# A change to a kernel

A Trainium2 kernel in Tile for eight cores. Each change is traced through the code before it is run; then its result is given, and at the end why.

## The inputs

From the reference program:

~~~python
kernel_name = 'mk_conv_seq_d2_conv_nhwc96_6575f0'
~~~

The reference program's inputs, by name, type and shape, before any split over the cores:

~~~text
x: bfloat16 [4, 128, 96, 96]
L0_conv_g_w: bfloat16 [64, 128]
L0_conv_g_b: bfloat16 [64]
L0_conv_theta_w: bfloat16 [64, 128]
L0_conv_theta_b: bfloat16 [64]
L0_conv_phi_w: bfloat16 [64, 128]
L0_conv_phi_b: bfloat16 [64]
L0_conv_W_w: bfloat16 [128, 64]
L0_conv_W_b: bfloat16 [128]
L0_conv_bn_gamma: bfloat16 [128]
L0_conv_bn_beta: bfloat16 [128]
L0_conv_bn_mean: bfloat16 [128]
L0_conv_bn_var: bfloat16 [128]
L1_conv_g_w: bfloat16 [64, 128]
L1_conv_g_b: bfloat16 [64]
L1_conv_theta_w: bfloat16 [64, 128]
L1_conv_theta_b: bfloat16 [64]
L1_conv_phi_w: bfloat16 [64, 128]
L1_conv_phi_b: bfloat16 [64]
L1_conv_W_w: bfloat16 [128, 64]
L1_conv_W_b: bfloat16 [128]
L1_conv_bn_gamma: bfloat16 [128]
L1_conv_bn_beta: bfloat16 [128]
L1_conv_bn_mean: bfloat16 [128]
L1_conv_bn_var: bfloat16 [128]
~~~

## The kernel

This version passes the check below.

~~~python
import concourse.bass as bass
import concourse.tile as tile
from concourse import mybir
from concourse.libnrt import (
    PhysicalAddress,
    get_dma_mask_from_physical,
    logical_to_physical_core_id,
)
from concourse.masks import make_identity
BF16 = mybir.dt.bfloat16
F32 = mybir.dt.float32
ALU = mybir.AluOpType
AX = mybir.AxisListType
ACTF = mybir.ActivationFunctionType
ENG = mybir.EngineType
C, CI, H, W = 128, 64, 96, 96
HQ = 48 * 96
SHIFT = 32.0
GW = 66
PIECES = [[0, 1, 2], [3, 4], [5, 6, 7, 8]]
PIECE_OF = {t: k for k, ts in enumerate(PIECES) for t in ts}
PIECE_W = [len(t) * (128 + GW) for t in PIECES]
HALF = [0, 0, 1, 0, 1, 0, 1, 0, 1]
CHUNKS = [[(512 * c, 512) for c in range(9)], [(512 * c, 512) for c in range(8)] + [(4096, 384), (4480, 128)]]
def input_shard_spec():
    return {}
def half_of(side, t):
    return 1 if (side == 1 and t == 0) else HALF[t]
def make_groups():
    seq = [(0, 0, 0, 0), (0, 1, 0, 0), (0, 0, 0, 1), (0, 0, 0, 2), (0, 1, 0, 1), (0, 1, 0, 2)]
    def add(l, chs, side, tiles):
        for ch in chs:
            seq.extend((l, ch, side, t) for t in tiles)
    for pr in ((3, 4), (5, 6), (7, 8)):
        add(0, (0, 1), 0, pr)
    add(0, (0, 1), 1, (0, 1, 2))
    for pr in ((3, 4), (5, 6), (7, 8)):
        add(0, (0, 1), 1, pr)
    def full(l, ch):
        add(l, (ch,), 0, range(1, 9))
        seq.extend([(l, ch, 0, 0), (l, ch, 1, 0)])
        add(l, (ch,), 1, range(1, 9))
    for ch in range(2, 9):
        full(0, ch)
    for ch in (0, 1):
        add(1, (ch,), 0, (1, 2, 3, 4, 0))
        add(1, (ch,), 1, (0, 1, 2, 3, 4))
    add(1, (0, 1), 0, range(5, 9))
    add(1, (0, 1), 1, range(5, 9))
    for ch in range(2, 8):
        full(1, ch)
    groups = [[[seq[0]]]]
    rest = seq[1:]
    groups += [[[v] for v in rest[i:i + 2]] for i in range(0, len(rest), 2)]
    for ch in (8, 9):
        lo = [(1, ch, 0, t) for t in (0, 1, 3, 5, 7)] + [(1, ch, 1, t) for t in (1, 3, 5, 7)]
        hi = [(1, ch, 1, t) for t in (0, 2, 4, 6, 8)] + [(1, ch, 0, t) for t in (2, 4, 6, 8)]
        per = 512 // CHUNKS[1][ch][1]
        groups += [[lo[j:j + per], hi[j:j + per]] for j in range(0, 9, per)]
    return groups
def kernel(tc, ins, outs):
    nc = tc.nc
    out = outs[0]
    x_in = ins["x"]
    all8 = [list(range(8))]
    with (
        tc.sbuf_pool(name="const", bufs=1) as cp,
        tc.sbuf_pool(name="work", bufs=2) as wp,
        tc.sbuf_pool(name="pp", bufs=22) as pp,
        tc.psum_pool(name="ps_s", bufs=2) as ps_s,
        tc.psum_pool(name="ps_acc", bufs=1) as ps_acc,
        tc.psum_pool(name="ps_m", bufs=2) as ps_m,
    ):
        xs = cp.tile([C, HQ], BF16, name="xs")
        ov = cp.tile([C, 8, HQ], BF16, name="ov")
        th = cp.tile([128, HQ], BF16, name="th")
        own = [[cp.tile([128, PIECE_W[k]], BF16, name=f"own{l}_{k}") for k in range(3)] for l in range(2)]
        rcv = [[cp.tile([128, PIECE_W[k]], BF16, name=f"rcv{l}_{k}") for k in range(3)] for l in range(2)]
        rca = [cp.tile([128, 128], BF16, name=f"rca{l}") for l in range(2)]
        phc = [[[cp.tile([128, len(PIECES[k]) * 128], BF16, name=f"phc{l}_{s}_{k}") for k in range(3)] for s in range(2)] for l in range(2)]
        rcps = cp.tile([128, 2, 10, 4], F32, name="rcps")
        negc = cp.tile([128, 1], F32, name="negc")
        warm = cp.tile([128, 1], F32, name="warm")
        ident = cp.tile([128, 128], BF16, name="ident")
        aa = [cp.tile([128, 128], BF16, name=f"aa{l}") for l in range(2)]
        zz = cp.tile([128, 512], BF16, name="zz")
        mhalf = cp.tile([128, 2], F32, name="mhalf")
        veps = cp.tile([128, 2], F32, name="veps")
        rstd = cp.tile([128, 2], F32, name="rstd")
        mean = [cp.tile([128, 1], F32, name=f"mean{l}") for l in range(2)]
        prm = []
        for l in range(2):
            prm.append({
                "tp": cp.tile([128, 128], BF16, name=f"tp{l}"),
                "gw": cp.tile([64, 128], BF16, name=f"gw{l}"),
                "tb": cp.tile([128, 1], BF16, name=f"tb{l}"),
                "ww": cp.tile([128, 64], BF16, name=f"ww{l}"),
                "gb": cp.tile([64, 1], BF16, name=f"gb{l}"),
                "bn": cp.tile([128, 5], BF16, name=f"bn{l}"),
                "wt": cp.tile([128, 384], BF16, name=f"wt{l}"),
                "tbf": cp.tile([128, 1], F32, name=f"tbf{l}"),
                "inv": cp.tile([128, 1], F32, name=f"inv{l}"),
                "wsc": cp.tile([128, 64], BF16, name=f"wsc{l}"),
                "wT": cp.tile([64, 128], BF16, name=f"wT{l}"),
                "dlt": cp.tile([128, 1], F32, name=f"dlt{l}"),
                "beff": cp.tile([128, 1], F32, name=f"beff{l}"),
            })
        def wload(eng, l):
            g = lambda n: ins[f"L{l}_conv_{n}"][:]
            eng.dma_start(out=prm[l]["tp"][0:64, :], in_=g("theta_w"))
            eng.dma_start(out=prm[l]["tp"][64:128, :], in_=g("phi_w"))
            eng.dma_start(out=prm[l]["gw"][:], in_=g("g_w"))
        def bload(eng, l):
            g = lambda n: ins[f"L{l}_conv_{n}"][:]
            for h in range(2):
                eng.dma_start(out=prm[l]["tb"][h * 64:(h + 1) * 64, :], in_=g("theta_b")[:, None])
        def eload(eng, l):
            g = lambda n: ins[f"L{l}_conv_{n}"][:]
            eng.dma_start(out=prm[l]["ww"][:], in_=g("W_w"))
            eng.dma_start(out=prm[l]["gb"][:], in_=g("g_b")[:, None])
            for j, nm in enumerate(["W_b", "bn_gamma", "bn_beta", "bn_mean", "bn_var"]):
                eng.dma_start(out=prm[l]["bn"][:, j:j + 1], in_=g(nm)[:, None])
        nc.vector.memset(zz[:], 0.0)
        g0 = lambda nm: ins[f"L0_conv_{nm}"][:]
        nc.gpsimd.dma_start(out=prm[0]["gw"][:], in_=g0("g_w"))
        make_identity(nc, ident[:])
        nc.scalar.dma_start(out=prm[0]["tp"][64:128, :], in_=g0("phi_w"))
        with tc.manual_schedule(engines={ENG.SP}):
            nc.sync.dma_start(out=prm[0]["tp"][0:64, :], in_=g0("theta_w"))
            for k in range(3):
                for arm in tc.SwitchCoreId([ENG.SP], n=128):
                    r = arm.logical % 8
                    src = x_in[r // 2, :, (r % 2) * 48 + 16 * k:(r % 2) * 48 + 16 * k + 16, :].rearrange("c h w -> c (h w)")
                    nc.sync.dma_start(out=xs[:, k * 1536:(k + 1) * 1536], in_=src)
                if k == 0:
                    bload(nc.sync, 0)
            eload(nc.sync, 0)
            wload(nc.sync, 1)
            bload(nc.sync, 1)
            eload(nc.sync, 1)
        nc.vector.memset(negc[:], -SHIFT)
        nc.vector.memset(rcps[:], 1.0)
        for l in range(2):
            for k in range(3):
                nc.gpsimd.memset(own[l][k][:, len(PIECES[k]) * 128:], 1.0)
        nc.gpsimd.memset(mhalf[:], -0.5)
        def m_tile(shape, dt, name):
            return ps_m.tile(shape, dt, name=name, tag="m")
        def prep_weights(l):
            d = prm[l]
            pt = m_tile([128, 192], BF16, "pt")
            nc.tensor.transpose(pt[:, 0:128], d["tp"][:], ident[:])
            nc.tensor.transpose(pt[:, 128:192], d["gw"][:], ident[0:64, 0:64])
            nc.vector.tensor_copy(d["wt"][:, 0:128], pt[:, 64:192])
            dup = lambda v: v.unsqueeze(1).to_broadcast([128, 2, 64])
            nc.vector.tensor_copy(d["wt"][:, 128:256].rearrange("p (a b) -> p a b", a=2), dup(pt[:, 64:128]))
            nc.vector.tensor_copy(d["wt"][:, 256:384].rearrange("p (a b) -> p a b", a=2), dup(pt[:, 0:64]))
            nc.vector.tensor_copy(d["tbf"][:], d["tb"][:])
        def prep_rstd():
            for l in range(2):
                nc.vector.tensor_scalar(out=veps[:, l:l + 1], in0=prm[l]["bn"][:, 4:5], scalar1=1e-5, scalar2=None, op0=ALU.add)
            nc.gpsimd.tensor_tensor(out=rstd[:], in0=veps[:], in1=mhalf[:], op=ALU.pow)
        def prep_bn(l):
            d = prm[l]
            bn = d["bn"]
            nc.vector.tensor_mul(d["inv"][:], rstd[:, l:l + 1], bn[:, 1:2])
            nc.vector.tensor_scalar(out=d["wsc"][:], in0=d["ww"][:], scalar1=d["inv"][:, 0:1], scalar2=None, op0=ALU.mult)
            nc.vector.tensor_sub(d["dlt"][:], bn[:, 0:1], bn[:, 3:4])
            nc.vector.scalar_tensor_tensor(out=d["beff"][:], in0=d["dlt"][:], scalar=d["inv"][:, 0:1], in1=bn[:, 2:3], op0=ALU.mult, op1=ALU.add)
            pw = m_tile([64, 128], BF16, "pw")
            nc.tensor.transpose(pw[:], d["wsc"][:], ident[:])
            nc.vector.tensor_copy(d["wT"][:], pw[:])
        def prep_bn2(l):
            d = prm[l]
            pb = m_tile([128, 1], F32, "pb")
            nc.tensor.matmul(pb[:], lhsT=d["wT"][:], rhs=d["gb"][:], start=True, stop=True)
            nc.vector.tensor_add(d["beff"][:], d["beff"][:], pb[:])
        def theta_mm(l, ch, ps):
            nc.tensor.matmul(ps, lhsT=prm[l]["wt"][:, 256:384], rhs=xs[:, ch * 512:(ch + 1) * 512], start=True, stop=True)
        def theta(l, ch):
            pth = m_tile([128, 512], F32, "pth")
            theta_mm(l, ch, pth[:])
            nc.vector.tensor_scalar(out=th[:, ch * 512:(ch + 1) * 512], in0=pth[:], scalar1=prm[l]["tbf"][:, 0:1], scalar2=None, op0=ALU.add)
        def pcol(t):
            k = PIECE_OF[t]
            return k, PIECES[k].index(t)
        def pool2(dst, ps):
            nc.vector.tensor_reduce(
                out=dst.rearrange("p (r j) -> p r j", j=16),
                in_=ps.rearrange("p (r a j b) -> p r j a b", a=2, b=2, j=16),
                axis=AX.XY, op=ALU.max)
        def conv_mm(l, t, ps, w0):
            rb, cg = divmod(t, 3)
            xt = xs[:].rearrange("c (h w) -> c h w", w=W)[:, rb * 16:(rb + 1) * 16, cg * 32:(cg + 1) * 32]
            nc.tensor.matmul(ps, lhsT=prm[l]["wt"][:, w0:w0 + 128], rhs=xt, start=True, stop=True)
        def conv_pool(l, t, ps):
            k, j = pcol(t)
            pool2(own[l][k][:, j * 128:(j + 1) * 128], ps)
        def conv(l, t, ps):
            conv_mm(l, t, ps, HALF[t] * 64)
            conv_pool(l, t, ps)
        def conv_a(l, ps):
            conv_mm(l, 0, ps, 128)
            conv_a_pool(l, ps)
        def conv_a_pool(l, ps):
            pool2(aa[l][:], ps)
            nc.vector.tensor_reduce(out=mean[l][:], in_=aa[l][:], axis=AX.X, op=ALU.add)
            sub(l, phc[l][0][0][0:64, 0:128], aa[l][0:64, :], 0, 64)
        def sub(l, dst, src, p0=0, p1=128):
            nc.vector.tensor_scalar(out=dst, in0=src, scalar1=128.0, scalar2=mean[l][p0:p1, 0:1], op0=ALU.mult, op1=ALU.subtract)
        def center(l, t0, t1):
            k, j0 = pcol(t0)
            _, j1 = pcol(t1)
            sl = slice(j0 * 128, (j1 + 1) * 128)
            sub(l, phc[l][0][k][:, sl], own[l][k][:, sl])
        def g_transpose(l, k, act=False):
            nt = len(PIECES[k])
            pgt = m_tile([128, nt, 64], F32, "pgt")
            for j, t in enumerate(PIECES[k]):
                gs = slice(64 - HALF[t] * 64, 128 - HALF[t] * 64)
                nc.tensor.matmul(pgt[:, j, :], lhsT=own[l][k][:, j * 128:(j + 1) * 128], rhs=ident[:, gs], start=True, stop=True)
            off = nt * 128
            gv = own[l][k][:, off:off + nt * GW].rearrange("p (n e) -> p n e", e=GW)
            if act:
                nc.scalar.activation(gv[:, :, 0:64], pgt[:], ACTF.Copy)
            else:
                nc.vector.tensor_copy(gv[:, :, 0:64], pgt[:])
        def gsl(l, side, t):
            k, j = pcol(t)
            off = len(PIECES[k]) * 128 + j * GW
            return (own if side == 0 else rcv)[l][k][:, off:off + 65]
        def phl(l, side, t):
            k, j = pcol(t)
            h = half_of(side, t)
            return phc[l][side][k][h * 64:(h + 1) * 64, j * 128:(j + 1) * 128]
        shared = [r[:] for rr in rcv for r in rr] + [r[:] for r in rca] + [ov[:]]
        with tc.collective(replica_groups=all8, shared_outs=shared, sems=16) as cc:
            def pair_mask(ps):
                return get_dma_mask_from_physical(ps, ps ^ 1)
            pair_bits = bin(get_dma_mask_from_physical(0, 1)).count("1")
            def exchange(l, k):
                sem = cc.sems[l * 3 + k]
                for arm in tc.SwitchCoreId([ENG.Pool], n=128):
                    ps = arm.pa.phys
                    pa = PhysicalAddress.from_phys(ps ^ 1)
                    kw = dict(remote_sem=sem, pid=pa.pnc, routing_id=pa.rid, dma_engine_mask=pair_mask(ps))
                    cc.remote_dma(rcv[l][k][:], own[l][k][:], **kw)
                    if k == 0:
                        cc.remote_dma(rca[l][64:128, :], own[l][0][0:64, 0:128], **kw)
            def receive(l, k):
                sem = cc.sems[l * 3 + k]
                acq = [rcv[l][k][:]] + ([rca[l][64:128, :]] if k == 0 else [])
                cc.wait_inc(sem, pair_bits * len(acq), acquire=acq)
                nt = len(PIECES[k])
                if k == 0:
                    sub(l, phc[l][1][0][64:128, 0:128], rca[l][64:128, :], 64, 128)
                c0 = 128 if k == 0 else 0
                sub(l, phc[l][1][k][:, c0:nt * 128], rcv[l][k][:, c0:nt * 128])
            def send_out(ch):
                sem = cc.sems[6 + ch]
                q0, qn = CHUNKS[1][ch]
                sl = slice(q0, q0 + qn)
                dst = out.rearrange("b c (t h) w -> c b t (h w)", t=2)
                src = ov[:].rearrange("p (b t) q -> p b t q", t=2)
                last = ch == 9
                for arm in tc.SwitchCoreId([ENG.Pool, ENG.SP] + [ENG.Activation] * last, n=256):
                    lg = arm.logical
                    base = lg - lg % 8
                    r = lg % 8
                    nid = arm.node_id_4 & 1
                    phys = [logical_to_physical_core_id(base + q, nid, trn_type="TRN2") for q in range(8)]
                    if r == 0:
                        tot = sum(bin(get_dma_mask_from_physical(phys[q], phys[0])).count("1") for q in range(1, 8))
                        cc.wait_inc(sem, tot, acquire=[ov[:, 1:8, sl]])
                        for t in range(2):
                            eng = nc.scalar if last and t else nc.sync
                            eng.dma_start(out=dst[:, :, t, sl], in_=src[:, :, t, sl])
                    else:
                        pa = PhysicalAddress.from_phys(phys[0])
                        cc.remote_dma(ov[:, r, sl], ov[:, 0, sl], remote_sem=sem, pid=pa.pnc, routing_id=pa.rid,
                                      dma_engine_mask=get_dma_mask_from_physical(phys[r], phys[0]))
            groups = make_groups()
            n = len(groups)
            s_ps, p_sb = {}, {}
            received = set()
            total = {}
            for g in groups:
                for b in g:
                    for v in b:
                        total[v[:2]] = total.get(v[:2], 0) + 1
            def ensure(i):
                if i >= n:
                    return
                for b in groups[i]:
                    for (l, ch, side, t) in b:
                        key = (l, PIECE_OF[t])
                        if side == 1 and key not in received:
                            received.add(key)
                            receive(*key)
            def width(g):
                return len(g[0]) * CHUNKS[g[0][0][0]][g[0][0][1]][1]
            def qk(i):
                g = groups[i]
                nb = 2
                s = ps_s.tile([128, nb, 512], F32, name=f"s{nb}", tag=f"s{nb}")
                s_ps[i] = s
                cols = max(len(b) for b in g)
                for c in range(cols):
                    for j, b in enumerate(g):
                        if c >= len(b):
                            continue
                        l, ch, side, t = b[c]
                        q0, qn = CHUNKS[l][ch]
                        h = half_of(side, t)
                        nc.tensor.matmul(s[:, j, c * qn:(c + 1) * qn], lhsT=phl(l, side, t),
                                         rhs=th[h * 64:(h + 1) * 64, q0:q0 + qn], start=True, stop=True)
            pvq = []
            def ex(i):
                g = groups[i]
                nb = 2
                w = width(g)
                p = pp.tile([128, nb, 512], BF16, name=f"p{nb}", tag=f"p{nb}")
                nc.scalar.activation(p[:, 0:len(g), 0:w], s_ps.pop(i)[:, 0:len(g), 0:w], ACTF.Exp, bias=-SHIFT, scale=1.0 / 128)
                for j, b in enumerate(g):
                    for c, v in enumerate(b):
                        pvq.append((v, p, j, c))
            accs, done, ys = {}, {}, {}
            tasks = []
            def pv(entry):
                (l, ch, side, t), p, j, c = entry
                q0, qn = CHUNKS[l][ch]
                key = (l, ch)
                if key not in accs:
                    accs[key] = [ps_acc.tile([128, 4, 65], F32, name=f"acc{h}", tag=f"acc{h}") for h in range(2)]
                    done[key] = 0
                acc = accs[key]
                k = done[key]
                done[key] += 1
                g1 = gsl(l, side, t)
                for qt in range(qn // 128):
                    for h in range(2):
                        nc.tensor.matmul(acc[h][:, qt, :], lhsT=p[h * 64:(h + 1) * 64, j, c * qn + qt * 128:c * qn + (qt + 1) * 128],
                                         rhs=g1[h * 64:(h + 1) * 64, :],
                                         start=(k == 0 and qt == 0), stop=(done[key] == total[key]),
                                         skip_group_check=True)
                return done[key] == total[key]
            def norm(l, ch):
                a0, a1 = accs[(l, ch)]
                nq = CHUNKS[l][ch][1] // 128
                t0 = wp.tile([128, 4, 65], F32, name="t0", tag="t0")
                nc.vector.tensor_copy(t0[:, 0:nq, :], a0[:, 0:nq, :])
                nc.vector.tensor_add(t0[:, 0:nq, :], t0[:, 0:nq, :], a1[:, 0:nq, :])
                r = rcps[:, l, ch, 0:nq]
                nc.vector.reciprocal(r, t0[:, 0:nq, 64])
                y = wp.tile([128, 4, 64], BF16, name="y", tag="y")
                nc.vector.tensor_mul(y[:, 0:nq, :], t0[:, 0:nq, 0:64], r.unsqueeze(2).to_broadcast([128, nq, 64]))
                ys[(l, ch)] = y
            def transp(l, ch):
                y = ys[(l, ch)]
                nq = CHUNKS[l][ch][1] // 128
                pt = m_tile([64, 4, 128], BF16, "pty")
                for qt in range(nq):
                    nc.tensor.transpose(pt[:, qt, :], y[:, qt, :], ident[:])
                yt = wp.tile([64, 512], BF16, name="yt", tag="yt")
                nc.vector.tensor_copy(yt[:, 0:nq * 128], pt[:, 0:nq, :].rearrange("p a b -> p (a b)"))
                ys[(l, ch)] = yt
            def wconv(l, ch):
                yt = ys.pop((l, ch))
                q0, qn = CHUNKS[l][ch]
                po = m_tile([128, 512], F32, "po")
                nc.tensor.matmul(po[:, 0:qn], lhsT=prm[l]["wT"][:], rhs=yt[:, 0:qn], start=True, stop=True)
                sl = slice(q0, q0 + qn)
                dst = xs[:, sl] if l == 0 else ov[:, 0, sl]
                nc.vector.scalar_tensor_tensor(out=dst, in0=po[:, 0:qn], scalar=prm[l]["beff"][:, 0:1], in1=xs[:, sl], op0=ALU.add, op1=ALU.add)
                if l == 1:
                    send_out(ch)
            def conv_task(t):
                conv(1, t, m_tile([128, 512], F32, "pph")[:])
                if t in (2, 4, 6, 8):
                    center(1, t - 1, t)
            def conv_a_task():
                conv_a(1, m_tile([128, 512], F32, "pph")[:])
            def g_task(k):
                g_transpose(1, k)
                exchange(1, k)
            def finish_chunk(l, ch, i):
                norm(l, ch)
                new = [(0, i + 2, lambda: transp(l, ch)), (0, i + 4, lambda: wconv(l, ch))]
                if l == 0:
                    if ch == 8:
                        for t in PIECES[2]:
                            new.append((0, i + 5, lambda t=t: conv_task(t)))
                        new.append((0, i + 8, lambda: g_task(2)))
                        new.append((1, i + 8, lambda: theta(1, ch)))
                    else:
                        new.append((1, i + 6, lambda: theta(1, ch)))
                        if ch == 2:
                            new.append((1, i + 6, conv_a_task))
                            new.append((1, i + 6, lambda: conv_task(0)))
                            new.append((1, i + 6, lambda: conv_task(1)))
                            new.append((1, i + 6, lambda: conv_task(2)))
                            new.append((1, i + 6, lambda: g_task(0)))
                        if ch == 5:
                            new.append((1, i + 6, lambda: conv_task(3)))
                            new.append((1, i + 6, lambda: conv_task(4)))
                            new.append((1, i + 6, lambda: g_task(1)))
                tasks.extend(new)
            def run_tasks(i, cap):
                for k in range(cap):
                    ready = [j for j, t in enumerate(tasks) if t[1] <= i]
                    if not ready:
                        return k
                    tasks.pop(min(ready, key=lambda j: (tasks[j][0], j)))[2]()
                return cap
            with tc.manual_schedule(engines={ENG.PE, ENG.Activation, ENG.DVE}):
                nc.scalar.activation(warm[:], negc[:], ACTF.Exp, bias=-SHIFT, scale=1.0)
                wz = [ps_s.tile([128, 2, 512], F32, name="s2", tag="s2") for _ in range(2)]
                for j in range(9):
                    nc.tensor.matmul(wz[j % 2][:, 0, :], lhsT=zz[:, 0:128], rhs=zz[:], start=True, stop=True)
                prep_weights(0)
                banks = {}
                nka = [0]
                def mm(t, tag):
                    if tag == "m":
                        ps = m_tile([128, 512], F32, "pka")
                    else:
                        ps = ps_acc.tile([128, 512], F32, name=f"k{tag}", tag=tag)
                    banks[t] = ps
                    if t == "a":
                        conv_mm(0, 0, ps[:], 128)
                    else:
                        conv_mm(0, t, ps[:], HALF[t] * 64)
                def pool(t):
                    if t == "a":
                        conv_a_pool(0, banks[t][:])
                    else:
                        conv_pool(0, t, banks[t][:])
                def theta_pe(ch):
                    ps = m_tile([128, 512], F32, "pth")
                    theta_mm(0, ch, ps[:])
                    banks["t", ch] = ps
                def theta_act(ch):
                    nc.scalar.activation(th[:, ch * 512:(ch + 1) * 512], banks["t", ch][:], ACTF.Identity, bias=prm[0]["tbf"][:], scale=1.0)
                def filler():
                    ps = m_tile([128, 512], F32, "fill")
                    nc.tensor.matmul(ps[:], lhsT=zz[:, 0:128], rhs=zz[:], start=True, stop=True)
                mm("a", "m")
                theta_pe(0)
                mm(1, "acc0")
                mm(2, "acc1")
                pool("a")
                mm(3, "m")
                theta_act(0)
                pool(1)
                center(0, 1, 1)
                qk(0)
                mm(0, "acc0")
                ex(0)
                theta_pe(1)
                theta_act(1)
                pool(2)
                center(0, 2, 2)
                qk(1)
                mm(4, "acc1")
                qk(2)
                pool(0)
                pool(3)
                mm(5, "m")
                ex(1)
                g_transpose(0, 0, act=True)
                exchange(0, 0)
                mm(6, "acc0")
                pool(4)
                center(0, 3, 4)
                qk(3)
                ex(2)
                mm(7, "acc1")
                pool(5)
                qk(4)
                ex(3)
                g_transpose(0, 1, act=True)
                exchange(0, 1)
                mm(8, "acc0")
                pool(6)
                center(0, 5, 6)
                qk(5)
                ex(4)
                pool(7)
                qk(6)
                pool(8)
                center(0, 7, 8)
                ex(5)
                qk(7)
                g_transpose(0, 2, act=True)
                exchange(0, 2)
                tasks.append((0, 6, prep_rstd))
                for ch in range(2, 9):
                    tasks.append((0.2 if ch == 2 else 1, 6, lambda ch=ch: theta(0, ch)))
                tasks.append((0, 10, lambda: prep_bn(0)))
                tasks.append((0, 12, lambda: prep_bn2(0)))
                tasks.append((0.5, 14, lambda: prep_weights(1)))
                tasks.append((0.5, 16, lambda: prep_bn(1)))
                tasks.append((0.5, 18, lambda: prep_bn2(1)))
                for i in range(6, n):
                    ex(i)
                    ensure(i + 3)
                    if i + 2 < n:
                        qk(i + 2)
                    budget = 3 * 512
                    fin = False
                    cur = None
                    k = 0
                    while budget > 0 and k < len(pvq) and not fin:
                        v = pvq[k][0]
                        if cur is None:
                            open_ = [c for c in accs if done[c] < total[c]]
                            cur = open_[0] if open_ else v[:2]
                        if v[:2] != cur:
                            k += 1
                            continue
                        budget -= CHUNKS[v[0]][v[1]][1]
                        fin = pv(pvq.pop(k))
                    if fin:
                        finish_chunk(cur[0], cur[1], i)
                    did = run_tasks(i, 1)
                    if budget >= 1024 and not did:
                        filler()
                i = n
                while pvq or tasks:
                    while pvq:
                        v = pvq[0][0]
                        if pv(pvq.pop(0)):
                            finish_chunk(v[0], v[1], i)
                            break
                    run_tasks(i + 100, 100)
~~~

## The check

Each version is built for the chip and then run in the instruction-level simulator with its race detector on. The run must end, and the outputs must be finite and agree with the reference within bounds. A version can fail by a data race, a semaphore race, a deadlock, NaN or inf, wrong values, a read of memory that it has not written, or a refusal by the build. The simulator fills memory that was never written with NaN and refuses most reads of bytes that still belong to an earlier tile. Tile gives a tile its slot at its first write; tiles of one tag take their slots in the order in which the code first writes them, while other ready work may be reordered; a deadlock over slots is found when the kernel is built. The race detector takes semaphore waits and drains, with what follows from them, as order. Queue order serves between TensorE's matmuls and transposes, except in the row-tile case below; on another engine it does not order a compute instruction's write after an earlier compute instruction's read, whatever the distance. It also counts as data races, when nothing orders them, two engines on one PSUM bank and 32-partition quadrant, reads included; two matmuls from different row tiles of one tiling mode into one bank and quadrant; and two Pool instructions in which different Q7 cores both read or both write the same 16 partitions, the cores being counted from each operand's start partition. A wait on an engine's compute instruction covers its earlier compute instructions. Most reads of SBUF or PSUM bytes last written under another tensor's name are refused, padding included.

## Change 1, to the kernel above

~~~diff
--- before.py
+++ after.py
@@ -385,7 +385,8 @@
                 exchange(1, k)
             def finish_chunk(l, ch, i):
                 norm(l, ch)
-                new = [(0, i + 2, lambda: transp(l, ch)), (0, i + 4, lambda: wconv(l, ch))]
+                lag = (1, 2) if (l, ch) == (1, 8) else (2, 4)
+                new = [(0, i + lag[0], lambda: transp(l, ch)), (0, i + lag[1], lambda: wconv(l, ch))]
                 if l == 0:
                     if ch == 8:
                         for t in PIECES[2]:
@@ -473,6 +474,7 @@
                 pool(4)
                 center(0, 3, 4)
                 qk(3)
+                filler()
                 ex(2)
                 mm(7, "acc1")
                 pool(5)
@@ -487,12 +489,15 @@
                 ex(4)
                 pool(7)
                 qk(6)
+                filler()
                 pool(8)
                 center(0, 7, 8)
+                g_transpose(0, 2)
+                exchange(0, 2)
+                filler()
                 ex(5)
                 qk(7)
-                g_transpose(0, 2, act=True)
-                exchange(0, 2)
+                filler()
                 tasks.append((0, 6, prep_rstd))
                 for ch in range(2, 9):
                     tasks.append((0.2 if ch == 2 else 1, 6, lambda ch=ch: theta(0, ch)))
@@ -506,7 +511,10 @@
                     ensure(i + 3)
                     if i + 2 < n:
                         qk(i + 2)
-                    budget = 3 * 512
+                    backlog = len(pvq) > 5
+                    budget = (3 if backlog and i % 2 == 0 else 2) * 512
+                    if i >= n - 4:
+                        budget = 8 * 512
                     fin = False
                     cur = None
                     k = 0
@@ -522,8 +530,8 @@
                         fin = pv(pvq.pop(k))
                     if fin:
                         finish_chunk(cur[0], cur[1], i)
-                    did = run_tasks(i, 1)
-                    if budget >= 1024 and not did:
+                    did = run_tasks(i, 0 if backlog and i % 2 == 0 else 1)
+                    if budget >= 512 and not did:
                         filler()
                 i = n
                 while pvq or tasks:
~~~

### Trace

1. The diff by hunk.
 - `finish_chunk`: for (1, 8) `transp` and `wconv` become ready at i+1 and i+2.
 - Prologue after `qk(3)`: a `filler()`, a [128,512] F32 tile of PSUM tag "m" (2 slots).
 - Prologue after `qk(6)`: two fillers. `g_transpose(0, 2)` and `exchange(0, 2)` move before `ex(5)`, with the evacuation on VectorE instead of ScalarE. One more filler follows `qk(7)`.
 - Main loop: `budget` falls from 3·512 to 2·512, except on even i with `len(pvq) > 5`; it is 8·512 for the last four i. This affects tag "p2" (22 slots).
 - `run_tasks(i, 1)` becomes `run_tasks(i, 0 if backlog and i % 2 == 0 else 1)`. This affects when `theta`, `prep_*`, `transp`, `wconv`, `conv_task` and `g_task` are emitted, so `th`, `xs`, `wt` and `own`. The filler threshold drops to 512.

2. Lag for (1, 8). `y` comes from `norm`, emitted in the same iteration before any task. `transp` precedes `wconv` in `tasks` at equal priority, and is ready earlier. `ys` is therefore filled before each read. This closes.

3. Prologue filler after `qk(3)`. Can its "m" slot form a cycle? The preceding "m" tiles are `mm(5, "m")`, read by `pool(5)`, and the `pgt` of `g_transpose(0, 0, act=True)`, read by a ScalarE copy emitted earlier. If the slot of tile 5 is taken, PE waits for `pool(5)`. That follows `pool(4)` and `center(0, 3, 4)` on VectorE, which need `mm(4)`, `mm(3)` and `mm(5)`, all ahead of the filler on PE. There is no cycle. The operand `zz` is fully memset.

4. Moved `g_transpose(0, 2)`. It reads `own[0][2]` columns of tiles 5 to 8, whose `pool(5)` to `pool(8)` are all emitted before it. Its output is [128,4,64] F32, 1024 bytes, within one bank. VectorE may read PSUM and write bf16 SBUF. The exchange follows the copy, and the tail ones come from the gpsimd memset of the same tile. The other fillers write "m" tiles whose earlier users are already emitted. This closes.

5. Slots of "p2". Does the lower budget let an old p tile outlive 22 successors? Entry e of `seq` lies in group ceil(e/2). Chunks (0,0) and (0,1) interleave over entries 0 to 35, and only one chunk's accumulators are open, so chunk 1 waits.
 - Chunk 0's 18 entries lie in groups 0,1,2,3,4,5,6,7,8,9,10,10,12,13,14,15,16,17.
 - i=6 issues 3, i=7 issues 2, i=8 issues 3, i=9 issues 2 (10 in all), i=10 issues 2 (12). After that it takes them as they arrive, and the 18th goes at i=17.
 - Chunk 1 opens at i=18 with groups 1, 2, 3. Group 1 is consumed at i=18, before `ex(23)` takes a slot. Then 2, 3, 2, 3, 2, 3 complete it at i=24.
 - Chunk 2 (entries 36 to 53, groups 18 to 27) runs over i=25 to 32, before `ex(40)`.
 No slot cycle arises here.

6. Is `backlog` true on every even i early on? After `ex(i)` the queue has received 2i+1 entries. Lengths: i=6: 13; i=8: 17−5=12; i=10: 21−10=11; i=12: 25−12=13; i=14: 29−14=15; i=16: 33−16=17; i=18: 37−18=19; i=20: 41−23=18; i=22: 45−28=17; i=24: 49−33=16. All exceed 5, so no task runs on any even i from 6 to 24. One runs on each odd i.

7. Which tasks run on the odd trips? Selection is by lowest priority number, then list order, among those with ready time ≤ i.
 - i=7: `prep_rstd` (0).
 - i=9: `theta(0, 2)` (0.2).
 - i=11: `prep_bn(0)` (0, ready at 10).
 - i=13: `prep_bn2(0)` (0, ready at 12).
 - i=15: `prep_weights(1)` (0.5, ready at 14).
 - i=17: `prep_bn(1)` (0.5). Chunk 0 finishes here, adding `transp` at 19 and `wconv` at 21.
 - i=19: `transp(0,0)`.
 - i=21: `wconv(0,0)`.
 - i=23: `prep_bn2(1)` (0.5).
 - i=25: the first priority-1 task, `theta(0, 3)`.
 Chunk 1 finishing at i=24 adds nothing ready before 26.

8. When is each `theta` needed? `qk(i + 2)` is emitted in trip i ahead of `run_tasks`, and reads `rhs=th[h * 64:(h + 1) * 64, q0:q0 + qn]`.
 - Chunk 2: its first entry 36 is in group 18, so `qk(18)` in trip 16. `theta(0, 2)` ran in trip 9. This closes.
 - Chunk 3: its first entry 54 is (0, 3, 0, 1). `rest` index 53 gives group 53//2 + 1 = 27. `qk(27)` is emitted in trip 25, before that trip's `run_tasks`, so `theta(0, 3)` had to run by trip 24. By step 7 it runs later in trip 25.

9. Does anything else write `th[:, 1536:2048]` first? The prologue writes columns 0 to 1023 through `theta_act(0)` and `theta_act(1)`. `theta(0, 2)` writes 1024 to 1535. `theta(1, …)` comes later. `th` has no memset. PE is under `manual_schedule`, and dependencies follow the order of the code, so `qk(27)` is a read ahead of the write and no wait can place the later `theta(0, 3)` before it. HALF[1] = 0, so the matmul streams `th[0:64, 1536:2048]`, bytes never written. Under the old `run_tasks(i, 1)` even trips supplied the missing slots.

10. Remaining places, briefly. Later tasks such as `theta(0, 4)` and the layer-1 convolutions are also delayed, but they come after group 27. The writer emitted after the reader is ordered as a write after a read, so no race precedes this. No new operand is illegal for its engine.

11. Weighing. The prologue changes and p slots hold. The halved task rate makes `qk(27)` read unwritten columns of `th` on every schedule, since emission order is fixed by the Python. The simulator's NaN fill would carry this into the exponentials, but the fault met first is the read itself. The forecast is a read of memory never written.

Verdict before the run: it reads memory that it has not written, or goes out of bounds (chance of passing: 4 in 100).

### Result

The version read memory that it had not written, or went out of bounds.

~~~text
concourse.bass_interp.WorkerFailure: Worker process crashed during simulation: 1 (exit code 1), 2 (exit code 1), 3 (exit code 1), 4 (exit code 1), 5 (exit code 1), 6 (exit code 1), 7 (exit code 1), 8 (exit code 1)
Worker 1 raised RuntimeError: Attempt to read data for sbuf tensor th_114 (id: 8) accessed memory that's uninitialized
(The other workers' errors are in this exception's `raised`, and on stderr.)
~~~

## Trying a fix

Steps 7 and 8 found it: `th_114` is `th`, whose columns 1536:2048 `qk(27)` reads before `theta(0, 3)`. The repair needs one task per trip. Chunk (0, 8) must also finish by trip 81, hence the smaller `backlog` threshold: tiles 7 and 8 need centering before trip 90.

~~~diff
--- before.py
+++ after.py
@@ -512,5 +512,5 @@
                     if i + 2 < n:
                         qk(i + 2)
-                    backlog = len(pvq) > 5
+                    backlog = len(pvq) > 3
                     budget = (3 if backlog and i % 2 == 0 else 2) * 512
                     if i >= n - 4:
@@ -531,5 +531,5 @@
                     if fin:
                         finish_chunk(cur[0], cur[1], i)
-                    did = run_tasks(i, 0 if backlog and i % 2 == 0 else 1)
+                    did = run_tasks(i, 1)
                     if budget >= 512 and not did:
                         filler()
~~~

`theta(0, 3)` now runs in trip 8 and `theta(0, 8)` in trip 17. With threshold 5, chunk (0, 8) would finish in trip 82 and `qk(92)` would precede `conv_task(8)`. With 3 it finishes in 81, the convolutions run in 86 to 89 and `g_task(2)` in 90, before the reads of trips 90 and 91. Queue waits stay under 22 groups. The margin is one trip, so a miscount or an untested prologue filler is the main risk. Chance of passing: 85 in 100.

The patched version passed the check.

The run confirms that the uninitialized read is gone; the patched version was not run on a chip. Giving each trip a task cures it, but gives up the throttle on even trips. "The repair needs one task per trip" is too strong: each pending `theta` need only precede its reader. No run tested the `backlog` hunk alone, so the order of `conv_task(8)` and `qk(92)` rests on counting.

## Why change 1 failed

The deciding rule, from the message and the code, is that a read needs an earlier write, and the order in which the code emits the two settles which comes first. Before the change `run_tasks(i, 1)` protected these columns: `theta(0, 3)` ran in trip 8, long before `qk(27)` in trip 25. A chip would be harmed: the matmul would take whatever SBUF held (not run).

The trace in hindsight. The forecast was right. Steps 7 and 8 decided it. Recounted, chunk 0 finishes in trip 17 and chunk 1 in trip 24; the queue lengths of step 6 hold, and so do the group and the trip of step 8. The run of change 1 reached simulation, so the build raised no slot deadlock over the fillers or the "p2" tiles, the doubts of steps 3 and 5. The message confirms the tensor but not the columns or the trip. The patched version passed with the prologue changes, the lag and the lower budget in place, though with a smaller `backlog` threshold.

To carry over. When a change throttles a priority queue of deferred producers, count the slots left before each consumer's fixed emission point; a low-priority writer such as `theta` can slip behind its first reader, and Tile then orders the read ahead of the write.
